# A change to a kernel

A Trainium2 kernel in raw Bass. Each change is traced through the code before it is run; then its result is given, and at the end why.

## The inputs

From the reference program:

~~~python
kernel_name = 'mk_flamingo_gated_d2_seqx_r8_2a051a'
~~~

The reference program's inputs, by name, type and shape:

~~~text
x: float32 [64, 128, 128]
ctx_1024: float32 [64, 77, 128]
mask_BxS2_bf1: bool [64, 77]
g_xattn: float32 [2]
g_ffn: float32 [2]
L0_xattn_Wq: float32 [128, 1024]
L0_xattn_Wk: float32 [128, 1024]
L0_xattn_Wv: float32 [128, 1024]
L0_xattn_Wo: float32 [1024, 128]
L0_xattn_bo: float32 [128]
L0_ffn_W_in: float32 [128, 512]
L0_ffn_b_in: float32 [512]
L0_ffn_W_out: float32 [512, 128]
L0_ffn_b_out: float32 [128]
L1_xattn_Wq: float32 [1024, 128]
L1_xattn_Wkv: float32 [2048, 128]
L1_xattn_Wout: float32 [128, 1024]
L1_xattn_b_out: float32 [128]
L1_ffn_W_fc: float32 [512, 128]
L1_ffn_W_proj: float32 [128, 512]
~~~

## The kernel

This version passes the check below. Parts that the changes do not touch are left out, as marked.

~~~python
from contextlib import ExitStack
import concourse.bass as bass
import concourse.mybir as mybir
F32 = mybir.dt.float32
F32R = mybir.dt.float32r
BF16 = mybir.dt.bfloat16
U8 = mybir.dt.uint8
ALU = mybir.AluOpType
ACT = mybir.ActivationFunctionType
X_AXIS = mybir.AxisListType.X
BATCH, QUERIES, KEYS, CH = 64, 128, 77, 128
HEADS, HEAD_DIM, FF = 16, 64, 512
INNER = HEADS * HEAD_DIM
GROUP = 4
GROUPS = BATCH // GROUP
PAIR = 2 * GROUP
HK = HEADS * KEYS
CHUNKS = -(-HK // 128)
LAST = HK - 128 * (CHUNKS - 1)
# ... lines 20 to 23 left out
TILE_KEYS = 16
TILES = -(-KEYS // TILE_KEYS)
TAIL = KEYS - TILE_KEYS * (TILES - 1)
# ... lines 27 to 33 left out
FC = FF // 128
# ... lines 35 to 38 left out
STEPS, BETA, THRESHOLD = 5, 0.9, 1.0
RANGE, SCALE = 4, 3
def wait(engine, sem, value):
    if not isinstance(value, int) or value > 0:
        engine.wait_ge(sem, value)
def settle(engine, p):
    engine.wait_ge(p["const"], 4)
def keep_busy(nc, p, bank, count):
    for _ in range(count):
        nc.tensor.matmul(bank, p["ident"][:, :], p["ident"][:, :], start=True, stop=True)
# ... lines 49 to 60 left out
def load_x(sp, p, w, g):
    wait(sp, p["x_in"][g % 4], 16 * (g // 4))
    rows = slice(g * GROUP, (g + 1) * GROUP)
    sp.dma_start(p["X"][:, rows, :], w["x"][rows].rearrange("b q d -> q b d")).then_inc(p["x_in"][g % 4], 16)
def context_buffers(nc, s, layer):
    c = {"C": s.enter_context(nc.sbuf_tensor(f"C_{layer}", [KEYPAD, CTX, GROUP, CH], F32)),
         "Chi": s.enter_context(nc.sbuf_tensor(f"Chi_{layer}", [128, CTX, KEYCOLS], F32R)),
         "Clo": s.enter_context(nc.sbuf_tensor(f"Clo_{layer}", [128, CTX, KEYCOLS], F32R)),
         "Vhi": s.enter_context(nc.sbuf_tensor(f"Vhi_{layer}", [128, 2, OCTET], F32R)),
         "Vlo": s.enter_context(nc.sbuf_tensor(f"Vlo_{layer}", [128, 2, OCTET], F32R))}
# ... lines 71 to 77 left out
def turn_context(nc, p, c, bank, g):
    for b in range(GROUP):
        last = nc.tensor.transpose(bank[:, b * KEYPAD:(b + 1) * KEYPAD], c["C"][0:KEYPAD, g % CTX, b, :],
# ... lines 81 to 84 left out
def context_hi(nc, c, bank, g):
    nc.scalar.activation(by_key(c["Chi"][:, g % CTX, :], KEYS), by_key(bank, KEYPAD), ACT.Copy).then_inc(c["chi_out"], 1)
def context_lo(nc, c, bank, g):
    nc.vector.tensor_tensor(by_key(c["Clo"][:, g % CTX, :], KEYS), by_key(bank, KEYPAD),
                            by_key(c["Chi"][:, g % CTX, :], KEYS).bitcast(F32), ALU.subtract).then_inc(c["clo_out"], 1)
# ... lines 90 to 94 left out
        rows = by_key(whole[:, g % CTX, :], KEYS).bitcast(F32)
# ... lines 96 to 103 left out
def places(n, half, odd):
    return slice(8 * half + odd, 8 * half + 8, 2) if n == 0 else slice(2 * odd + half, HEADS, 4)
def fold_weights(nc, p, layer, w, loaded, ctx, ctx_dram):
    turn = "v" if "v" in w["turn"] else "o"
    with ExitStack() as tmp:
# ... lines 109 to 111 left out
        gcol = tmp.enter_context(nc.sbuf_tensor(f"gcol{layer}", [128, 1], F32))
# ... lines 113 to 120 left out
        sem = {n: tmp.enter_context(nc.semaphore(f"{n}_{layer}")) for n in
# ... lines 122 to 145 left out
        def _(pool):
            if layer == 0:
                nc.gpsimd.memset(p["ident"][:, :], 0.0).then_inc(p["const"], 1)
                nc.gpsimd.memset(p["identb"][:, :], 0.0).then_inc(p["const"], 1)
# ... lines 150 to 153 left out
                for m in (p["ident"], p["identb"]):
# ... lines 155 to 159 left out
        def _(pe):
            pe.wait_ge(p["const"], 4)
            spare = ctx_banks[1][:, 0:128]
            if layer == 0:
                keep_busy(nc, p, spare, 14)
# ... lines 165 to 171 left out
            keep_busy(nc, p, spare, 6 if layer == 0 else 2)
            for n in "vo":
                pe.wait_ge(loaded[n], 16)
            for half in range(2):
                pe.wait_ge(sem["turned_out"], half + 1)
                for j in range(4):
                    for odd in range(2):
                        rows = slice(64 * odd, 64 * odd + 64)
# ... lines 180 to 182 left out
            if layer == 1:
                keep_busy(nc, p, spare, 6)
# ... lines 185 to 187 left out
            keep_busy(nc, p, turn_banks[0][:, 0, :], 10)
        @block.scalar
        def _(act):
            act.dma_start(gcol[:, :], w["gate"].partition_broadcast(128)).then_inc(sem["params_in"], 16)
            act.dma_start(borow[:, :], w["bias"].partition_broadcast(128)).then_inc(sem["params_in"], 16)
            for half in range(2):
                act.wait_ge(sem["turned"], half + 1)
                nc.scalar.activation(heads_first[:, 4 * half:4 * half + 4, :], turn_banks[half][:, :, :],
                                     ACT.Copy).then_inc(sem["turned_out"], 1)
            for half in range(2):
                act.wait_ge(sem["folded"], half + 1)
                for odd in range(2):
                    nc.scalar.activation(p["Bhi"][:, places(1, half, odd), :], banks[2 * half + odd][:, :, :],
                                         ACT.Copy).then_inc(sem["hi_done"], 1)
# ... lines 202 to 206 left out
            nc.scalar.activation(p["gate"][:, :], gcol[:, :], ACT.Tanh).then_inc(sem["gate_done"], 1)
        @block.vector
        def _(dve):
            for i in range(CTX):
                nc.vector.memset(ctx["C"][:, i, :, :], 0.0).then_inc(sem["padded"], 1)
            if layer == 1:
                dve.wait_ge(m_in, 16)
                nc.vector.tensor_scalar(MB[:, :, :], M8[:, :].unsqueeze(1).to_broadcast([BATCH, HEADS, KEYS]),
                                        MASKED, -MASKED, ALU.mult, ALU.add).then_inc(bias_made, 1)
            for half in range(2):
# ... lines 217 to 220 left out
                for odd in range(2):
                    dve.wait_ge(sem["hi_done"], 2 * half + odd + 1)
                    heads = places(1, half, odd)
                    nc.vector.tensor_tensor(p["Blo"][:, heads, :], banks[2 * half + odd][:, :, :],
                                            p["Bhi"][:, heads, :].bitcast(F32), ALU.subtract).then_inc(sem["lo_done"], 1)
            dve.wait_ge(sem["gate_done"], 1)
            dve.wait_ge(sem["params_in"], 32)
            nc.vector.tensor_scalar(p["gbias"][:, :], borow[:, :], p["gate"][:, 0:1], None, ALU.mult)
def spiking_buffers(nc, s, G, ST, ctx):
# ... lines 230 to 232 left out
        rows = G[:, half, :, :, :].rearrange("p b h k -> p (b h k)")
        return rows[:, FC * 512 * i:FC * 512 * (i + 1)].rearrange("p (c n) -> p c n", n=512)
    d = {"R": [hidden(1, i) for i in range(2)], "R2": [hidden(0, i) for i in range(2)],
# ... lines 236 to 241 left out
def centre_rows(nc, p, d, rows):
    return nc.gpsimd.tensor_tensor(d["XC"], p["X"][:, rows, :], p["mv"][:, rows, 0:1].to_broadcast([128, GROUP, CH]),
                                   ALU.subtract).then_inc(d["xc_done"], 1)
def normalise_rows(nc, p, d, rows):
    return nc.gpsimd.tensor_tensor(d["XN"], d["XC"], p["rs"][:, rows].unsqueeze(2).to_broadcast([128, GROUP, CH]),
                                   ALU.mult).then_inc(d["xn_done"], 1)
def turn_rows(nc, p, d, bank):
    for b in range(GROUP):
        last = nc.tensor.transpose(bank[:, 128 * b:128 * b + 128], d["XN"][:, b, :], p["ident"][:, :])
    last.then_inc(d["xt_turned"], 1)
def up_chunk(nc, d, w, out, half, c):
    f = slice(128 * c, 128 * c + 128)
# ... lines 254 to 258 left out
def attention(nc, p, layer, ctx, G, ST, ctx_dram, w, loaded, ffn=None, early=None, spiking=None):
    with ExitStack() as s:
        def sb(name, shape, dt=F32):
            return s.enter_context(nc.sbuf_tensor(f"{name}_{layer}", shape, dt))
        def ps(name, shape):
            return s.enter_context(nc.psum_tensor(f"{name}_{layer}", shape, F32))
        def sem(name):
            handle = s.enter_context(nc.semaphore(f"{name}_{layer}"))
            if layer == 0:
                p["spent"].append(handle.num)
            return handle
# ... lines 270 to 283 left out
        RC = sb("RC", [128, 2, HEADS])
# ... lines 285 to 334 left out
        def probabilities(t, n):
# ... lines 336 to 338 left out
            if n < 2:
                e = e.rearrange("p h (t k) -> p t h k", k=TILE_KEYS)
                out = out.rearrange("p (t h k) -> p t h k", h=HEADS, k=TILE_KEYS)
                scale = RC[:, t % 2, :].unsqueeze(1).unsqueeze(3).to_broadcast([128, 2, HEADS, TILE_KEYS])
            else:
                out = out.rearrange("p (h k) -> p h k", k=TAIL)
                scale = RC[:, t % 2, :].unsqueeze(2).to_broadcast([128, HEADS, TAIL])
            return out, e, scale
# ... lines 347 to 349 left out
        def _(sp):
# ... lines 351 to 355 left out
            def fetch(t):
# ... lines 357 to 360 left out
                wait(sp, out_ready, t - VRING + 1)
# ... lines 362 to 405 left out
        def _(pe):
# ... lines 407 to 413 left out
            def make_keys(bank, g, head):
                out, hi, lo = bank[:, 0:KEYCOLS], Chi[:, g % CTX, :], Clo[:, g % CTX, :]
# ... lines 416 to 418 left out
            def make_values(bank, v):
                octet, t, q = v // BLOCKS, v % BLOCKS // QUARTERS, v % QUARTERS
                rows = tile_rows(t)
                out = bank[0:rows, :]
# ... lines 423 to 427 left out
            def turn_weight(n, half):
                step = 2 * "qk".index(n) + half
                pe.wait_ge(loaded[n], 16)
                wait(pe, w_turned_out, step - 1)
# ... lines 432 to 435 left out
            def fold(half):
# ... lines 437 to 441 left out
                for j in range(4):
                    for odd in range(2):
                        rows = slice(64 * odd, 64 * odd + 64)
# ... lines 445 to 452 left out
            for n in range(BLOCKS):
                wait(pe, first_out[n % 2], n // 2 - 1)
# ... lines 455 to 468 left out
            for n in range(BLOCKS, FIRST):
                wait(pe, first_out[n % 2], n // 2 - 1)
# ... lines 471 to 475 left out
            def begin_spiking(t):
                def turn_early(g, bank):
                    pe.wait_ge(early["xn_done"], g + 1)
                    turn_rows(nc, p, early, bank)
                def up(g, c, bank):
                    pe.wait_ge(early["xlo_out"], g + 1)
                    up_chunk(nc, early, spiking, bank[:, :], g % 2, c)
# ... lines 483 to 503 left out
            def slot(t):
# ... lines 505 to 508 left out
                def produce(j):
                    if j < len(todo):
                        kind, which = todo[j]
                        m = MADE[t] + j
                        wait(pe, made_out, m - 1)
# ... lines 514 to 522 left out
                def scores(u):
                    if not cur:
                        return
                    if u == 0 and b == 0:
                        pe.wait_ge(xt_out, group + 1)
                        wait(pe, made_out, MADE[t])
                    wait(pe, shifted, (t - 1) * 3 + u + 1)
# ... lines 530 to 539 left out
                def turn_probs(n):
# ... lines 541 to 543 left out
                    if n < 2:
                        wait(pe, p_out, (t - 1) * 3 + n - 1 if n else (t - 1) * 3)
# ... lines 546 to 556 left out
                def weigh(n):
# ... lines 558 to 560 left out
                    if n == 0:
                        wait(pe, x_done, t - 1)
# ... lines 563 to 576 left out
                if b == 2 and nxt:
                    wait(pe, x_done, t - 1)
                    turn_x(group + 1)
                if b == 3 and cur and group + CTX < GROUPS:
                    wait(pe, x_done, t - 1)
# ... lines 582 to 589 left out
                if layer == 0 and t == 17:
                    pe.wait_ge(x_done, t - 1)
                    pe.wait_ge(f_step, ROUNDED)
                    for c in range(FC):
                        last = nc.tensor.transpose(pO[:, 64 * c:64 * c + 64].bitcast(BF16), WQ[:, c, :], p["identb"][:, :])
# ... lines 595 to 600 left out
                if layer == 0 and not cur:
                    keep_busy(nc, p, pP[0][:, 0:128], 8)
# ... lines 603 to 616 left out
                if not todo:
# ... lines 618 to 621 left out
                    if not cur:
                        keep_busy(nc, p, pP[0][:, 0:128], 12)
# ... lines 624 to 631 left out
        def _(act):
            def x_out(g):
                act.wait_ge(xt_turned, g + 1)
                nc.scalar.activation(XT[:, g % 2, :, :].rearrange("p b q -> p (b q)"), pO[:, :],
                                     ACT.Copy).then_inc(xt_out, 1)
            def keys_out(bank, g, head):
                return nc.scalar.activation(G[0:live, g % 2, :, head, :],
                                            bank[0:live, 0:KEYCOLS].rearrange("p (b k) -> p b k", k=KEYS), ACT.Copy)
            def values_out(bank, v):
                rows = tile_rows(v % BLOCKS // QUARTERS)
                wait(act, sent[v % RING], 16 * (v // RING))
                return nc.scalar.activation(ST[0:rows, v % RING, :], bank[0:rows, :], ACT.Copy)
            def weight_out(n, half):
                act.wait_ge(w_turned, 2 * "qk".index(n) + half + 1)
                nc.scalar.activation(hd[n][:, 4 * half:4 * half + 4, :], pT[half][:, :, :], ACT.Copy).then_inc(w_turned_out, 1)
            def fold_hi(half):
                act.wait_ge(folded, half + 1)
                for odd in range(2):
                    nc.scalar.activation(p["Ahi"][:, places(0, half, odd), :], fold_banks[half][odd], ACT.Copy,
                                         scale=HEAD_DIM ** -0.5).then_inc(ahi_out, 1)
# ... lines 652 to 667 left out
            def early_hi(g, bank):
                act.wait_ge(early["xt_turned"], g + 1)
                nc.scalar.activation(early["Xhi"][g % 2], bank[:, :], ACT.Copy).then_inc(early["xhi_out"], 1)
            def early_hidden(chunks):
                for g, c, bank in chunks:
                    act.wait_ge(sent[c], 16 * sends(OCTETS * BLOCKS, c))
                    wait(act, early["square_done"], (g - 1) * FC + c + 1)
                    act.wait_ge(early["up_ready"], g * FC + c + 1)
                    nc.scalar.activation(ST[:, c, :], bank[:, :], ACT.Relu).then_inc(early["relu_done"], 1)
                for g, c, bank in chunks:
# ... lines 678 to 680 left out
            def slot(t):
# ... lines 682 to 685 left out
                def produced(j):
                    if j < len(todo):
                        kind, which = todo[j]
                        m = MADE[t] + j
                        if b == 0 and j == 0:
                            wait(act, score_ready, t * 3)
# ... lines 692 to 702 left out
                def probs_out(n):
                    if prev:
# ... lines 705 to 707 left out
                        if n == 0:
                            wait(act, out_ready, t - 1)
                        nc.scalar.activation(PT[0:rows, c0:c1, :], pT[n % 2][0:rows, 0:c1 - c0, :],
                                             ACT.Copy).then_inc(p_out, 1)
# ... lines 712 to 721 left out
                if layer == 0 and t == 5:
                    act.wait_ge(f_turned, 1)
                    nc.scalar.activation(WT[:, :, :].rearrange("p c n -> p (c n)"), pO[:, :], ACT.Copy).then_inc(f_copied, 1)
                if layer == 0 and t == 17:
                    act.wait_ge(f_back, 1)
                    nc.scalar.activation(ffn["WIN"][:, :], pO[:, 0:FF // 2].bitcast(BF16), ACT.Copy).then_inc(f_done, 1)
# ... lines 728 to 761 left out
        def _(dve):
            def statistics(g):
                if layer == 0:
                    dve.wait_ge(p["x_in"][g % 4], 16 * (g // 4 + 1))
                for b in range(GROUP):
                    last = nc.vector.bn_stats(BN[:, b, :], p["X"][:, g * GROUP + b, :])
# ... lines 768 to 773 left out
                wait(dve, rs_done, g)
                nc.vector.tensor_scalar(VE[:, :], MV[:, :, 1], EPS, None, ALU.add).then_inc(ve_done, 1)
            def normalise(g):
                dve.wait_ge(rs_done, g + 1)
                wait(dve, xt_turned, g)
                for b in range(GROUP):
                    last = nc.vector.tensor_scalar(XN[:, b, 0:live], p["X"][:, g * GROUP + b, 0:live], MV[:, b, 0:1],
                                                   RS[:, b:b + 1], ALU.subtract, ALU.mult)
                last.then_inc(xn_done, 1)
            def statistics_after(n, first, stop):
                rows = slice(first, stop)
                for t in range(first, stop):
                    last = nc.vector.bn_stats(BN[:, t % GROUP, :], p["X"][:, t, :])
# ... lines 787 to 791 left out
                if layer == 0:
                    nc.vector.tensor_reduce(p["rowmax"][:, rows], p["X"][:, rows, :], X_AXIS, ALU.max)
                dve.wait_ge(mv2_done, n + 1)
                nc.vector.tensor_scalar(p["rs"][:, rows], p["mv"][:, rows, 1], EPS, None, ALU.add).then_inc(ve2_done, 1)
                if layer == 0:
                    nc.vector.tensor_reduce(p["rowmin"][:, rows], p["X"][:, rows, :], X_AXIS, ALU.min)
            if layer == 1:
                nc.vector.memset(XN[:, :, live:CH], 1.0).then_inc(one_done, 1)
            def fold_lo(half):
                for odd in range(2):
                    dve.wait_ge(ahi_out, 2 * half + odd + 1)
                    heads = places(0, half, odd)
                    nc.vector.scalar_tensor_tensor(
                        out=p["Alo"][:, heads, :], in0=fold_banks[half][odd], scalar=HEAD_DIM ** -0.5,
                        in1=p["Ahi"][:, heads, :].bitcast(F32), op0=ALU.mult, op1=ALU.subtract).then_inc(alo_out, 1)
            for n in range(1, BLOCKS, 2):
                dve.wait_ge(first_made, n + 1)
                rows = tile_rows(n // QUARTERS)
                wait(dve, sent[n % RING], 16 * (n // RING))
# ... lines 811 to 827 left out
            def normalise_last(n):
# ... lines 829 to 831 left out
                out, e, scale = probabilities(t, n)
                nc.vector.tensor_tensor(out, e, scale, ALU.mult).then_inc(last_ready, 1)
            def largest_weights():
# ... lines 835 to 844 left out
                nc.vector.tensor_scalar(SC[:, :, :], SC[:, :, :], 127.0, None, ALU.mult).then_inc(f_step, 1)
            def round_weights():
# ... lines 847 to 849 left out
                for c in range(FC):
                    nc.vector.tensor_scalar(WOUT[:, c, :], WOUT[:, c, :], SC[:, 1, c:c + 1], ROUND, ALU.mult, ALU.add)
                for c in range(FC):
                    nc.vector.tensor_scalar(WT[:, c, :], WT[:, c, :], SC[:, 0, c:c + 1], ROUND, ALU.mult, ALU.add)
                nc.vector.drain()
                nc.vector.tensor_scalar(WQ[:, :, :], WT[:, :, :], ROUND, None, ALU.subtract).then_inc(f_step, 1)
            def scale_weights():
                WOUT, inv = ffn["WOUT"], ffn["inv"]
                for c in range(FC):
                    nc.vector.tensor_scalar(WOUT[:, c, :], WOUT[:, c, :], ROUND, inv[:, 1, c:c + 1],
                                            ALU.subtract, ALU.mult)
            def early_lo(g, bank):
                dve.wait_ge(early["xhi_out"], g + 1)
                nc.vector.tensor_tensor(early["Xlo"][g % 2], bank[:, :], early["Xhi"][g % 2].bitcast(F32),
                                        ALU.subtract).then_inc(early["xlo_out"], 1)
            def slot(t):
# ... lines 866 to 875 left out
                def shift(u):
                    if cur:
                        h0, h1 = UNITS[u]
                        if u == 0:
                            wait(dve, prob_ready, (t - 1) * 3)
                        dve.wait_ge(max_done, t * 3 + u + 1)
                        nc.vector.tensor_tensor(E[t % 2][:, h0:h1, :],
                                                pS[u][:, 0:(h1 - h0) * KEYS].rearrange("p (h k) -> p h k", k=KEYS),
                                                MX[:, h0:h1].unsqueeze(2).to_broadcast([128, h1 - h0, KEYS]),
                                                ALU.subtract).then_inc(shifted, 1)
                def residual(n):
                    dve.wait_ge(out_ready, n + 1)
                    dve.wait_ge(xb_done, n // GROUP + 1)
                    row = p["X"][:, n, :]
                    nc.vector.scalar_tensor_tensor(out=row, in0=pO[:, 0:CH], scalar=p["gate"][:, 0:1], in1=row,
                                                   op0=ALU.mult, op1=ALU.add).then_inc(x_done, 1)
# ... lines 892 to 913 left out
                if cur:
                    parts = UNITS if t >= BATCH - GROUP else [(0, HEADS)]
                    for n, (h0, h1) in enumerate(parts):
                        dve.wait_ge(exp_done, t * 3 + (n + 1 if len(parts) == 3 else 3))
                        last = nc.vector.tensor_reduce(SM[:, h0:h1], E[t % 2][:, h0:h1, :], X_AXIS, ALU.add)
# ... lines 919 to 943 left out
        def _(pool):
            def inverse_deviation(g):
                pool.wait_ge(ve_done, g + 1)
                wait(pool, xn_done, g)
                nc.gpsimd.tensor_tensor(RS[:, :], VE[:, :], p["half"][:, 0:GROUP], ALU.pow).then_inc(rs_done, 1)
            def add_bias(g):
                pool.wait_ge(xn_done, g + 1)
                rows = p["X"][:, g * GROUP:(g + 1) * GROUP, :]
                nc.gpsimd.tensor_tensor(rows, rows, p["gbias"][:, :].unsqueeze(1).to_broadcast([128, GROUP, CH]),
                                        ALU.add).then_inc(xb_done, 1)
            def normalise(t, n):
                out, e, scale = probabilities(t, n)
                nc.gpsimd.tensor_tensor(out, e, scale, ALU.mult).then_inc(prob_ready, 1)
            def early_rows(g):
                rows = slice(g * GROUP, (g + 1) * GROUP)
# ... lines 959 to 961 left out
                wait(pool, early["xn_done"], g)
                centre_rows(nc, p, early, rows)
                pool.wait_ge(early["xc_done"], g + 1)
                wait(pool, early["xt_turned"], g)
                normalise_rows(nc, p, early, rows)
            def deviation_after(g):
                rows = slice(g * GROUP, (g + 1) * GROUP)
# ... lines 969 to 972 left out
            if layer == 1:
                pool.wait_ge(loaded["q"], 16)
                body = hd["q"][:, :, 0:CH - 1]
                nc.gpsimd.tensor_tensor(body, body, hd["q"][:, :, CH - 1:CH].to_broadcast([128, INNER_CHUNKS, CH - 1]),
                                        ALU.subtract).then_inc(centred, 1)
# ... lines 978 to 981 left out
            for t in range(BATCH):
# ... lines 983 to 988 left out
                if b == 3 and group + CTX < GROUPS:
                    later = (group + CTX) // 2
                    wait(pool, made, MADE[PAIR * (later - 2)])
                    tile_context(nc, pool, ctx, group + CTX)
                if t < BATCH - 1:
                    pool.wait_ge(recip_done, t + 1)
                    wait(pool, p_turned, (t - 1) * 3)
# ... lines 996 to 1004 left out
def quantised_ffn(nc, p, w, next_w, next_loaded, spiking):
    with ExitStack() as s:
        def sb(name, shape, dt=F32):
            return s.enter_context(nc.sbuf_tensor(name, shape, dt))
        def sem(name):
            return s.enter_context(nc.semaphore("f0_" + name))
# ... lines 1011 to 1021 left out
        gate = sb("gate_f0", [128, 1])
# ... lines 1023 to 1037 left out
        pU = [s.enter_context(nc.psum_tensor(f"u_pu{i}", [128, 512], F32)) for i in range(FC)]
        pF = s.enter_context(nc.psum_tensor("pF", [128, 512], F32))
        pP = s.enter_context(nc.psum_tensor("pP", [128, 512], F32))
        pD = pU[0:2]
# ... lines 1042 to 1050 left out
        def _(sp):
            sp.dma_start(gcol[:, :], w["gate"].partition_broadcast(128)).then_inc(gate_in, 16)
# ... lines 1053 to 1059 left out
        def _(pool):
            def normalise(g):
                half, rows = g % 2, slice(g * GROUP, (g + 1) * GROUP)
                if g >= 2:
                    pool.wait_ge(xq_ready, g - 1)
                nc.gpsimd.tensor_tensor(XN[half], p["X"][:, rows, :], p["mv"][:, rows, 0:1].to_broadcast([128, GROUP, CH]),
                                        ALU.subtract).then_inc(centred, 1)
                pool.wait_ge(centred, g + 1)
                nc.gpsimd.tensor_tensor(XN[half], XN[half], p["rs"][:, rows].unsqueeze(2).to_broadcast([128, GROUP, CH]),
                                        ALU.mult).then_inc(xn_ready, 1)
# ... lines 1070 to 1074 left out
            for g in range(GROUPS):
                rows = p["X"][:, g * GROUP:(g + 1) * GROUP, :]
                nc.gpsimd.tensor_tensor(rows, rows, gbias[:, :].unsqueeze(1).to_broadcast([128, GROUP, CH]),
                                        ALU.add).then_inc(biased, 1)
        @block.tensor
        def _(pe):
# ... lines 1081 to 1089 left out
            keep_busy(nc, p, spare, 9)
            pe.wait_ge(step_, RANGE)
            across(0)
            keep_busy(nc, p, spare, 4)
            turn(0)
            for g in range(GROUPS):
# ... lines 1096 to 1099 left out
                for c in range(FC):
                    wait(pe, gelu_done, g * FC + c - FC + 1)
                    f = slice(128 * c, 128 * c + 128)
                    nc.tensor.matmul(pU[c][:, :], WIN[:, f], HI[g % 2], start=True, stop=False)
                    nc.tensor.matmul(pU[c][:, :], WIN[:, f], LO[g % 2], start=False, stop=True).then_inc(up_ready, 1)
                if g == 1:
                    pe.wait_ge(raw_in, 32)
                    for c in range(FC):
                        n = slice(128 * c, 128 * c + 128)
# ... lines 1109 to 1112 left out
            keep_busy(nc, p, spare, 19)
            pe.wait_ge(step_, RANGE + SCALE + 1)
            across(1)
            keep_busy(nc, p, spare, 12)
            for g in range(GROUPS):
# ... lines 1118 to 1121 left out
                for b in range(GROUP):
                    if g == 0:
                        pe.wait_ge(hq_ready, b + 1)
                    n = slice(128 * b, 128 * b + 128)
# ... lines 1126 to 1130 left out
        def _(act):
            def high(g):
# ... lines 1133 to 1135 left out
                nc.scalar.activation(HI[g % 2], pX[g % 2][:, :], ACT.Copy, bias=-ROUND).then_inc(hi_out, 1)
            act.wait_ge(gate_in, 16)
            nc.scalar.activation(gate[:, :], gcol[:, :], ACT.Tanh).then_inc(tanh, 1)
# ... lines 1139 to 1142 left out
            for g in range(GROUPS):
                if g + 1 < GROUPS:
                    high(g + 1)
                for c in range(FC):
                    act.wait_ge(up_ready, g * FC + c + 1)
                    nc.scalar.activation(HID[:, g, c, :], pU[c][:, :], ACT.Gelu, bias=b_in[:, c:c + 1],
                                         scale=in_scale[:, c:c + 1]).then_inc(gelu_done, 1)
            act.wait_ge(raw_turned, 1)
            nc.scalar.activation(spiking["Fhi"][:, :], pF[:, :], ACT.Copy).then_inc(fhi_out, 1)
            nc.scalar.activation(spiking["WP"][:, :, :].rearrange("p c d -> p (c d)"), pP[:, :], ACT.Copy)
        @block.vector
        def _(dve):
# ... lines 1155 to 1159 left out
            def scale_from(s):
                done(nc.vector.tensor_reduce(s[:, 1:2], pX[0][:, 0:128], X_AXIS, ALU.max))
                done(nc.vector.tensor_scalar(s[:, 1:2], s[:, 1:2], 1e-8, 1.0 / 32767.0, ALU.max, ALU.mult))
                done(nc.vector.reciprocal(s[:, 0:1], s[:, 1:2]))
            def quantise(g):
                dve.wait_ge(xn_ready, g + 1)
                wait(dve, xq_turned, g - 1)
                nc.vector.tensor_scalar(XQ[g % 2], XN[g % 2], sx[:, 0:1], ROUND, ALU.mult, ALU.add).then_inc(xq_ready, 1)
            def low(g):
# ... lines 1169 to 1171 left out
                nc.vector.scalar_tensor_tensor(out=LO[g % 2], in0=pX[g % 2][:, :], scalar=ROUND, in1=HI[g % 2],
                                               op0=ALU.subtract, op1=ALU.subtract).then_inc(lo_out, 1)
# ... lines 1174 to 1177 left out
            nc.vector.tensor_tensor(up[:, :], p["rowmax"][:, :], p["mv"][:, :, 0], ALU.subtract)
            done(nc.vector.tensor_tensor(down[:, :], p["mv"][:, :, 0], p["rowmin"][:, :], ALU.subtract))
            done(nc.vector.tensor_tensor(up[:, :], up[:, :], down[:, :], ALU.max))
            done(nc.vector.tensor_tensor(up[:, :], up[:, :], p["rs"][:, :], ALU.mult))
# ... lines 1182 to 1185 left out
            nc.vector.tensor_scalar(in_scale[:, :], inv[:, 0, :], sx[:, 1:2], None, ALU.mult).then_inc(scaled, 1)
# ... lines 1187 to 1190 left out
            nc.vector.tensor_scalar(gbias[:, :], brow[:, :], gate[:, 0:1], None, ALU.mult).then_inc(gbias_made, 1)
# ... lines 1192 to 1207 left out
            for b in range(GROUP):
                n = slice(128 * b, 128 * b + 128)
                nc.vector.tensor_scalar(HQ[0][:, :, n], HID[:, 0, :, n], sh[:, 0:1], ROUND,
                                        ALU.mult, ALU.add).then_inc(added, 1)
                dve.wait_ge(added, b + 2)
                nc.vector.tensor_scalar(HQ[0][:, :, n], HQ[0][:, :, n], ROUND, None, ALU.subtract).then_inc(hq_ready, 1)
            def quantise_hidden(g):
                if g >= 2:
                    dve.wait_ge(down_ready, g - 1)
                nc.vector.tensor_scalar(HQ[g % 2][:, :, :], HID[:, g, :, :], sh[:, 0:1], ROUND,
                                        ALU.mult, ALU.add).then_inc(added, 1)
                dve.wait_ge(added, GROUP + g + 1)
                nc.vector.tensor_scalar(HQ[g % 2][:, :, :], HQ[g % 2][:, :, :], ROUND, None,
                                        ALU.subtract).then_inc(hq_ready, 1)
            def residual(g):
                dve.wait_ge(down_ready, g + 1)
                dve.wait_ge(biased, g + 1)
                rows = p["X"][:, g * GROUP:(g + 1) * GROUP, :].rearrange("p b d -> p (b d)")
                nc.vector.scalar_tensor_tensor(out=rows, in0=pD[g % 2][:, :], scalar=small[:, 0:1], in1=rows,
                                               op0=ALU.mult, op1=ALU.add).then_inc(x_done, 1)
            quantise_hidden(1)
            done(nc.vector.tensor_scalar(small[:, :], sh[:, 1:2], gate[:, 0:1], None, ALU.mult))
            for g in range(2, GROUPS):
                residual(g - 2)
                quantise_hidden(g)
            residual(GROUPS - 2)
            dve.wait_ge(fhi_out, 1)
            nc.vector.tensor_tensor(spiking["Flo"][:, :], pF[:, :], spiking["Fhi"][:, :].bitcast(F32), ALU.subtract)
            residual(GROUPS - 1)
def spiking_ffn(nc, p, w, out_dram, d):
    with ExitStack() as s:
        def sb(name, shape, dt=F32):
            return s.enter_context(nc.sbuf_tensor("s_" + name, shape, dt))
        def ps(name, shape):
            return s.enter_context(nc.psum_tensor("s_" + name, shape, F32))
        def sem(name):
            return s.enter_context(nc.semaphore("s_" + name))
        Fhi, Flo, WP = w["Fhi"], w["Flo"], w["WP"]
        gcol, gate = sb("gcol", [128, 1]), sb("gate", [128, 1])
        Xhi, Xlo, R, R2 = (d[n] for n in ("Xhi", "Xlo", "R", "R2"))
        Y = [sb(f"Y{i}", [128, 512]) for i in range(2)]
        LEAK = [sb(f"LEAK{i}", [128, 512]) for i in range(2)]
        MEM = [sb(f"MEM{i}", [128, 512]) for i in range(2)]
        SPK = sb("SPK", [128, 2, STEPS, 512], BF16)
        O = [sb(f"O{i}", [128, GROUP, CH]) for i in range(2)]
        pX = ps("pX", [128, 512])
        pU = [ps(f"pU{i}", [128, 512]) for i in range(FC)]
        pY = [ps(f"pY{i}", [128, 512]) for i in range(2)]
        pC = ps("pC", [128, 512])
        in_gate, tanh = sem("in_gate"), sem("tanh")
        xc_done, xn_done, xt_turned, xhi_out, xlo_out, up_ready, relu_done, square_done = (d[n] for n in (
            "xc_done", "xn_done", "xt_turned", "xhi_out", "xlo_out", "up_ready", "relu_done", "square_done"))
# ... lines 1260 to 1265 stand in the diff
        AHEAD = 4
        LOOPED = (GROUPS - AHEAD) // 2
        def run(engine, step):
            for half in range(2):
                step(half, half, 0)
            with engine.Fori(1, LOOPED) as i:
                for half in range(2):
                    step(i * 2 + half, half, i)
# ... lines 1274 to 1279 stand in the diff
        def _(sp):
# ... lines 1281 to 1287 stand in the diff
            for half in range(2):
                sp.wait_ge(stored[half], 16 * (GROUPS // 2))
        @block.tensor
        def _(pe):
            def turn(g):
                pe.wait_ge(xn_done, g + 1)
                wait(pe, xlo_out, g)
                turn_rows(nc, p, d, pX)
            def up(g, half):
                pe.wait_ge(xhi_out, g + 1)
                pe.wait_ge(xlo_out, g + 1)
                for c in range(FC):
                    wait(pe, relu_done, g * FC + (c + 1 - FC))
                    up_chunk(nc, d, w, pU[c][:, :], half, c)
            def down(g, half, i):
                pe.wait_ge(square_done, (g + 1) * FC)
                if has(g, -2):
                    pe.wait_ge(leaked[half], i * LATER)
                    pe.wait_ge(y_out, g - 1)
                for b in range(GROUP):
                    for c in range(FC):
                        last = nc.tensor.matmul(pY[half][:, 128 * b:128 * b + 128],
                                                R2[half][:, c, 128 * b:128 * b + 128], WP[:, c, :],
# ... lines 1311 to 1321 stand in the diff
                if has(g, -2):
                    count(g + (-2), half, i + (-1))
                if has(g, 2):
                    up(g + 2, half)
# ... lines 1326 to 1334 stand in the diff
            def x_hi(g, half):
                act.wait_ge(xt_turned, g + 1)
                if has(g, -2):
                    act.wait_ge(up_ready, (g - 1) * FC)
                nc.scalar.activation(Xhi[half][:, :], pX[:, :], ACT.Copy).then_inc(xhi_out, 1)
            def hidden(g, half):
                for c in range(FC + 1):
                    if c < FC:
                        act.wait_ge(up_ready, g * FC + (c + 1))
                        if c == 0 and has(g, -2):
                            act.wait_ge(square_done, (g - 1) * FC)
                        nc.scalar.activation(R[half][:, c, :], pU[c][:, :], ACT.Relu).then_inc(relu_done, 1)
                    if c > 0:
                        act.wait_ge(relu_done, g * FC + c)
                        if c == 1 and has(g, -2):
                            act.wait_ge(y_ready, g - 1)
                        nc.scalar.activation(R2[half][:, c - 1, :], R[half][:, c - 1, :],
                                             ACT.Square).then_inc(square_done, 1)
            act.wait_ge(in_gate, 16)
            nc.scalar.activation(gate[:, :], gcol[:, :], ACT.Tanh).then_inc(tanh, 1)
            def step(g, half, i):
                act.wait_ge(y_ready, g + 1)
                if has(g, -2):
                    act.wait_ge(spiked[half], i * STEPS + (1 - STEPS))
                    act.wait_ge(leaked[half], i * LATER + (1 - LATER))
                nc.scalar.activation(Y[half][:, :], pY[half][:, :], ACT.Copy).then_inc(y_out, 1)
                if has(g, 2):
                    hidden(g + 2, half)
# ... lines 1363 to 1368 stand in the diff
                dve.wait_ge(xhi_out, g + 1)
                if has(g, -2):
                    dve.wait_ge(up_ready, (g - 1) * FC)
                nc.vector.tensor_tensor(Xlo[half][:, :], pX[:, :], Xhi[half][:, :].bitcast(F32),
                                        ALU.subtract).then_inc(xlo_out, 1)
            def stage(g, half, i, k):
                if k == 0:
                    dve.wait_ge(y_out, g + 1)
                    mem = Y[half]
                else:
                    dve.wait_ge(mem_done[half], i * LATER + k)
                    mem = MEM[half]
                if k < LATER:
                    nc.vector.scalar_tensor_tensor(out=LEAK[half][:, :], in0=mem[:, :], scalar=BETA,
                                                   in1=pY[half][:, :], op0=ALU.mult, op1=ALU.add
                                                   ).then_inc(leaked[half], 1)
                if k == 0 and has(g, -2):
                    dve.wait_ge(counted, g - 1)
                nc.vector.tensor_scalar(SPK[:, half, k, :], mem[:, :], THRESHOLD, None, ALU.is_gt
                                        ).then_inc(spiked[half], 1)
            def store(g, half, i):
                dve.wait_ge(counted, g + 1)
                if has(g, -2):
                    dve.wait_ge(stored[half], i * 16)
                nc.vector.scalar_tensor_tensor(
                    out=O[half][:, :, :].rearrange("p b d -> p (b d)"), in0=pC[:, :], scalar=gate[:, 0:1],
# ... lines 1395 to 1403 stand in the diff
                if has(g, -2):
                    store(g + (-2), half, i + (-1))
                stage(g, half, i, 1)
                if has(g, -1):
                    stage(g + (-1), 1 - half, before, 4)
                stage(g, half, i, 2)
# ... lines 1410 to 1420 stand in the diff
                wait(pool, xn_done, g)
                centre_rows(nc, p, d, bass.ds(g * GROUP, GROUP))
            def normalise(g):
                pool.wait_ge(xc_done, g + 1)
                wait(pool, xt_turned, g)
                normalise_rows(nc, p, d, bass.ds(g * GROUP, GROUP))
            def reset(g, half, i, k):
                pool.wait_ge(leaked[half], i * LATER + (k + 1))
                pool.wait_ge(spiked[half], i * STEPS + (k + 1))
                nc.gpsimd.tensor_tensor(MEM[half][:, :], LEAK[half][:, :], SPK[:, half, k, :],
                                        ALU.subtract).then_inc(mem_done[half], 1)
            centre(3)
            normalise(3)
            last_rows = slice(BATCH - GROUP, BATCH)
            nc.gpsimd.tensor_tensor(p["rs"][:, last_rows], p["rs"][:, last_rows], p["half"][:, 0:GROUP], ALU.pow
                                    ).then_inc(last_rs, 1)
# ... lines 1437 to 1442 stand in the diff
                reset(g, half, i, 1)
                if has(g, 4):
                    centre(g + 4)
                reset(g, half, i, 2)
# ... lines 1447 to 1453 stand in the diff
            return s.enter_context(nc.sbuf_tensor(name, shape, dt))
        p = {
            "X": sb("X", [128, BATCH, CH]), "ident": sb("ident", [128, 128]), "identb": sb("identb", [128, 128], BF16),
            "ones": sb("ones", [1, 128]), "tick": sb("tick", [128, 1]), "rs": sb("rs_after", [128, BATCH]), "onesb": sb("onesb", [1, 128], BF16), "half": sb("half", [128, GROUP]),
            "gate": sb("gate", [128, 1]), "gbias": sb("gbias", [128, CH]), "mv": sb("mv", [128, BATCH, 2]),
            "rowmax": sb("rowmax", [128, BATCH]), "rowmin": sb("rowmin", [128, BATCH]),
            "x_in": [s.enter_context(nc.semaphore(f"x_in{c}")) for c in range(4)],
            "stored": [s.enter_context(nc.semaphore(f"stored{i}")) for i in range(2)],
            "const": s.enter_context(nc.semaphore("const")),
        }
        p["work"] = sb("work", [128, 4 * INNER])
        w = ({"q": a["L0_xattn_Wq"], "k": a["L0_xattn_Wk"], "v": a["L0_xattn_Wv"], "o": a["L0_xattn_Wo"],
              "turn": "qkv", "bias": a["L0_xattn_bo"], "gate": a["g_xattn"][0:1], "x": a["x"]},
             {"q": a["L1_xattn_Wq"], "k": a["L1_xattn_Wkv"][0:INNER], "v": a["L1_xattn_Wkv"][INNER:2 * INNER],
              "o": a["L1_xattn_Wout"], "turn": "o", "bias": a["L1_xattn_b_out"], "gate": a["g_xattn"][1:2],
              "mask": a["mask_BxS2_bf1"]})
        loaded = [{n: s.enter_context(nc.semaphore(f"w_{n}_{layer}")) for n in "qkvo"} for layer in range(2)]
        p["spent"] = []
        p["bias"] = nc.dram_tensor("bias", (BATCH, HK), F32, kind="Internal").ap()
        p["bias_sent"] = s.enter_context(nc.semaphore("bias_sent"))
        p["values"] = nc.dram_tensor("values", (2, TILES, HEADS // 2, 128, 2 * CH), F32, kind="Internal").ap()
        def folded(layer, ffn=None, spiking=None):
            with ExitStack() as f:
                for n in ("Ahi", "Alo", "Bhi", "Blo"):
                    p[n] = f.enter_context(nc.sbuf_tensor(f"{n}{layer}", [128, HEADS, 128], F32R))
                ctx = context_buffers(nc, f, layer)
                fold_weights(nc, p, layer, w[layer], loaded[layer], ctx, a["ctx_1024"])
                G = f.enter_context(nc.sbuf_tensor(f"G_{layer}", [128, 2, GROUP, HEADS, KEYS], F32))
                ST = f.enter_context(nc.sbuf_tensor(f"ST_{layer}", [128, RING, 512], F32))
                early = spiking_buffers(nc, f, G, ST, ctx) if layer == 1 else None
                attention(nc, p, layer, ctx, G, ST, a["ctx_1024"], w[layer], loaded[layer], ffn, early, spiking)
                if layer == 1:
                    spiking_ffn(nc, p, spiking, out, early)
        spiking = {"W_fc": a["L1_ffn_W_fc"], "W_proj": a["L1_ffn_W_proj"], "gate": a["g_ffn"][1:2],
                   "Fhi": sb("Fhi", [128, FF], F32R), "Flo": sb("Flo", [128, FF], F32R),
                   "WP": sb("WP", [128, FC, CH])}
        with ExitStack() as f:
            ffn = {"W_in": a["L0_ffn_W_in"], "b_in": a["L0_ffn_b_in"], "W_out": a["L0_ffn_W_out"],
                   "b_out": a["L0_ffn_b_out"], "gate": a["g_ffn"][0:1],
                   "WIN": f.enter_context(nc.sbuf_tensor("WIN", [128, FF], BF16)),
                   "WOUT": f.enter_context(nc.sbuf_tensor("WOUT", [128, FC, CH], F32)),
                   "inv": f.enter_context(nc.sbuf_tensor("inv", [128, 2, FC], F32))}
# ... lines 1496 to 1515 left out
~~~

## The check

Each version is built for the chip and then run in the instruction-level simulator with its race detector on. The run must end, and the outputs must be finite and agree with the reference within bounds. A version can fail by a data race, a semaphore race, a deadlock, NaN or inf, wrong values, a read of memory that it has not written, or a refusal by the build. The simulator fills memory that was never written with NaN and refuses most reads of bytes that still belong to an earlier tile.

## Change 1, to the kernel above

~~~diff
--- before.py
+++ after.py
@@ -1260,6 +1260,9 @@
         y_ready, y_out, o_ready = (sem(n) for n in ("y_ready", "y_out", "o_ready"))
         leaked, mem_done, spiked = ([sem(f"{n}{i}") for i in range(2)] for n in ("leaked", "mem_done", "spiked"))
         counted, last_rs = sem("counted"), sem("last_rs")
+        gate_ready, turned_done, weighted, o_late, o_last = (sem(n) for n in (
+            "gate_ready", "turned_done", "weighted", "o_late", "o_last"))
+        LAST = GROUPS - 1
         stored = p["stored"]
         block = s.enter_context(nc.Block())
         LATER = STEPS - 1
@@ -1274,6 +1277,8 @@
             for i in range(LOOPED, GROUPS // 2):
                 for half in range(2):
                     step(2 * i + half, half, i)
+        def count_bank(g):
+            return pU[g - (LAST - 1)] if isinstance(g, int) and g >= LAST - 1 else pC
         def has(g, n):
             return not isinstance(g, int) or 0 <= g + n < GROUPS
         @block.sync
@@ -1281,7 +1286,13 @@
             sp.dma_start(gcol[:, :], w["gate"].partition_broadcast(128)).then_inc(in_gate, 16)
             def step(g, half, i):
                 settle(sp, p)
-                sp.wait_ge(o_ready, g + 1)
+                if isinstance(g, int) and g >= LAST - 2:
+                    if g == LAST:
+                        sp.wait_ge(o_last, 1)
+                    else:
+                        sp.wait_ge(o_late, g - (LAST - 3))
+                else:
+                    sp.wait_ge(o_ready, g + 1)
                 sp.dma_start(out_dram[bass.ds(g * GROUP, GROUP)].rearrange("b q d -> q b d"),
                              O[half][:, :, :]).then_inc(stored[half], 16)
             run(sp, step)
@@ -1311,11 +1322,17 @@
                                                 start=c == 0, stop=c == FC - 1)
                 last.then_inc(y_ready, 1)
             def count(g, half, i):
-                wait(pe, o_ready, g)
-                pe.wait_ge(spiked[half], (i + 1) * STEPS)
+                bank = count_bank(g)
+                if not (isinstance(g, int) and g >= LAST - 1):
+                    wait(pe, o_ready, g)
+                    pe.wait_ge(spiked[half], (i + 1) * STEPS)
                 for k in range(STEPS):
-                    last = nc.tensor.matmul(pC[:, :], p["identb"][:, :], SPK[:, half, k, :], start=k == 0,
+                    if isinstance(g, int) and g >= LAST - 1:
+                        pe.wait_ge(spiked[half], i * STEPS + k + 1)
+                    last = nc.tensor.matmul(bank[:, :], p["identb"][:, :], SPK[:, half, k, :], start=k == 0,
                                             stop=k == LATER)
+                    if isinstance(g, int) and g == LAST and k < LATER:
+                        keep_busy(nc, p, pU[3][:, 0:128], 4)
                 last.then_inc(counted, 1)
             def step(g, half, i):
                 down(g, half, i)
@@ -1326,9 +1343,9 @@
                 if has(g, 3):
                     turn(g + 3)
             run(pe, step)
-            keep_busy(nc, p, pU[0][:, 0:128], 18)
+            keep_busy(nc, p, pU[3][:, 0:128], 14)
             count(GROUPS - 2, 0, GROUPS // 2 - 1)
-            keep_busy(nc, p, pU[0][:, 0:128], 16)
+            keep_busy(nc, p, pU[3][:, 0:128], 4)
             count(GROUPS - 1, 1, GROUPS // 2 - 1)
         @block.scalar
         def _(act):
@@ -1363,6 +1380,11 @@
                 if has(g, 3):
                     x_hi(g + 3, 1 - half)
             run(act, step)
+            act.wait_ge(gate_ready, 1)
+            for g in (LAST - 2, LAST - 1):
+                act.wait_ge(counted, g + 1)
+                nc.scalar.activation(R[0][:, g - (LAST - 2), :], count_bank(g)[:, :], ACT.Copy,
+                                     scale=gate[:, 0:1]).then_inc(weighted, 1)
         @block.vector
         def _(dve):
             def x_lo(g, half):
@@ -1395,9 +1417,34 @@
                     in1=p["X"][:, bass.ds(g * GROUP, GROUP), :].rearrange("p b d -> p (b d)"),
                     op0=ALU.mult, op1=ALU.add).then_inc(o_ready, 1)
             dve.wait_ge(tanh, 1)
-            nc.vector.tensor_scalar(gate[:, :], gate[:, :], 1.0 / STEPS, None, ALU.mult)
+            nc.vector.tensor_scalar(gate[:, :], gate[:, :], 1.0 / STEPS, None, ALU.mult).then_inc(gate_ready, 1)
+            def turned_stage(k):
+                i, src, out = LAST // 2, (MEM[1] if k % 2 else Y[1]), (Y[1] if k % 2 else MEM[1])
+                sign, compare = (-1.0, ALU.is_lt) if k else (1.0, ALU.is_gt)
+                if k == 0:
+                    dve.wait_ge(y_out, GROUPS)
+                else:
+                    dve.wait_ge(turned_done, k)
+                if k < LATER:
+                    nc.vector.scalar_tensor_tensor(out=LEAK[1][:, :], in0=src[:, :], scalar=sign * BETA, in1=pY[1][:, :],
+                                                   op0=ALU.mult, op1=ALU.add).then_inc(leaked[1], 1)
+                if k == 0:
+                    dve.wait_ge(counted, LAST - 1)
+                nc.vector.tensor_scalar(SPK[:, 1, k, :], src[:, :], sign * THRESHOLD, None, compare).then_inc(spiked[1], 1)
+                if k < LATER:
+                    dve.wait_ge(leaked[1], i * LATER + k + 1)
+                    nc.vector.scalar_tensor_tensor(out=out[:, :], in0=src[:, :], scalar=sign * THRESHOLD, in1=LEAK[1][:, :],
+                                                   op0=compare, op1=ALU.subtract).then_inc(turned_done, 1)
             def step(g, half, i):
                 before = i if half else i + (-1)
+                if isinstance(g, int) and g == LAST:
+                    turned_stage(0)
+                    stage(LAST - 1, 0, i, 3)
+                    turned_stage(1)
+                    stage(LAST - 1, 0, i, 4)
+                    for k in range(2, STEPS):
+                        turned_stage(k)
+                    return
                 stage(g, half, i, 0)
                 if has(g, -1):
                     stage(g + (-1), 1 - half, before, 3)
@@ -1410,11 +1457,12 @@
                 if has(g, 3):
                     x_lo(g + 3, 1 - half)
             run(dve, step)
-            last = GROUPS // 2 - 1
-            stage(GROUPS - 1, 1, last, 3)
-            stage(GROUPS - 1, 1, last, 4)
-            store(GROUPS - 2, 0, last)
-            store(GROUPS - 1, 1, last)
+            dve.wait_ge(counted, GROUPS)
+            dve.wait_ge(stored[1], 16 * (GROUPS // 2 - 1))
+            nc.vector.scalar_tensor_tensor(
+                out=O[1][:, :, :].rearrange("p b d -> p (b d)"), in0=count_bank(LAST)[:, :], scalar=gate[:, 0:1],
+                in1=p["X"][:, LAST * GROUP:BATCH, :].rearrange("p b d -> p (b d)"),
+                op0=ALU.mult, op1=ALU.add).then_inc(o_last, 1)
         @block.gpsimd
         def _(pool):
             def centre(g):
@@ -1437,6 +1485,9 @@
             pool.wait_ge(last_rs, 1)
             def step(g, half, i):
                 before = i if half else i + (-1)
+                if isinstance(g, int) and g == LAST:
+                    reset(LAST - 1, 0, i, 3)
+                    return
                 reset(g, half, i, 0)
                 if has(g, -1):
                     reset(g + (-1), 1 - half, before, 3)
@@ -1447,7 +1498,12 @@
                 if has(g, 4):
                     normalise(g + 4)
             run(pool, step)
-            reset(GROUPS - 1, 1, GROUPS // 2 - 1, 3)
+            for g in (LAST - 2, LAST - 1):
+                half, rows = g % 2, slice(g * GROUP, (g + 1) * GROUP)
+                pool.wait_ge(weighted, g - (LAST - 3))
+                pool.wait_ge(stored[half], 16 * (g // 2))
+                nc.gpsimd.tensor_tensor(O[half][:, :, :].rearrange("p b d -> p (b d)"), R[0][:, g - (LAST - 2), :],
+                                        p["X"][:, rows, :].rearrange("p b d -> p (b d)"), ALU.add).then_inc(o_late, 1)
 def program(nc, a, out):
     with ExitStack() as s:
         def sb(name, shape, dt=F32):
~~~

### Trace

1. Hunks in order.
 - Adds semaphores `gate_ready`, `turned_done`, `weighted`, `o_late`, `o_last`, and a local `LAST = 15` (GROUPS = 64/4 = 16).
 - Adds `count_bank`: groups 14 and 15 use `pU[0]` and `pU[1]`, others `pC`.
 - SP: groups 13 and 14 wait on `o_late`, 15 on `o_last`.
 - PE: `count` waits per step for 14 and 15, and busy matmuls move to `pU[3]`.
 - ACT: a tail scales the counts of 13 and 14 into `R[0]`.
 - DVE: gate increment, `turned_stage`, a special step 15, a new tail for group 15.
 - Pool: step 15 is cut to one reset; a tail writes `O` for 13 and 14.

2. Trips. `AHEAD = 4`, `LOOPED = 6`: 0 and 1 are static, the loop starts at i = 1, and 12 to 15 are static with i = 6, 7. The special tests need an `int`, so looped trips keep the old path. Step 15 has i = 7, half = 1. `LAST` is local to this function and its closures, so the module's `LAST` elsewhere is untouched.

3. Which groups are stored, and by whom? DVE `step(g)` calls `store(g-2)`; the last is step 14, storing 12. That makes 13 increments of `o_ready`. Step 15 returns before a store of 13. SP at 12 waits `o_ready` 13, reached. At 13 it waits `o_late` 13-12 = 1, at 14 it waits 2, at 15 `o_last` 1. Pool gives two, DVE one. Each group is stored once.

4. PE `count(13)` runs in PE step 15 and waits `o_ready` 13 and `spiked[1]` 35. `store(12)` and `stage(13,1,6,4)` both lie in DVE step 14, before the new wait `dve.wait_ge(counted, LAST - 1)` = 14. PE `down(15)` needs `square_done` 64, `leaked[1]` 28 and `y_out` 14, none from DVE step 15. Then `y_ready` 16 lets ACT make `y_out` 16, which starts `turned_stage(0)`. No cycle here.

5. Can `count(14)` overwrite `pU[0]` while Relu reads it? PE step 15 has already passed `square_done` 64. The last Square waits `relu_done` 60+4 = 64, so all Relu reads of group 15 are complete. This covers `pU[0]`, `pU[1]` and the busy bank `pU[3]`. `up` does not run after group 15. Busy matmuls inside the sum of group 15 have start=True, but the Trainium skill's PSUM page limits that clear to the written bank, and `pU[3]` is not `pU[1]`. The sum survives.

6. Per-step waits. Group 14: `spiked[0]` 35+k+1, from 36 to 40. Group 15: `spiked[1]` 36 to 40. DVE step 14 gives 36 to 38 for group 14 and step 15 gives 39, 40. `turned_stage` increments `spiked[1]` five times. One engine increments each, so every threshold has one meaning.

7. DVE step 15 order: turned 0, stage(14,3), turned 1, stage(14,4), turned 2 to 4. stage(14,3) waits `mem_done[0]` 28+3 = 31, made by Pool step 14's reset k=2. It gives `leaked[0]` 32 and `spiked[0]` 39. Pool step 15's `reset(LAST - 1, 0, i, 3)` waits exactly 32 and 39 and makes `mem_done[0]` 32, which stage(14,4) awaits. The counts close. Removed Pool resets for 15 leave `mem_done[1]` at 28; its only later consumers would be `stage` calls on 15, which are gone.

8. Is `MEM[1]` free when `turned_stage(0)` writes it? The last Pool write is reset(13, k=3), `mem_done[1]` 28, awaited in stage(13,4). The last DVE read is that stage's spike compare, `spiked[1]` 35. `counted` 14 comes from a PE count that waited for `spiked[1]` 35, and DVE waits for it before the write. It also frees `SPK[:, 1]`. `LEAK[1]`: its last Pool reader ended with `mem_done[1]` 28. All three are ordered.

9. Ping-pong: k=0 reads `Y[1]`, writes `MEM[1]`; k=1 the reverse; k=2 again `Y[1]` to `MEM[1]`; k=3 back; k=4 reads `Y[1]`. From k=1 on, each read waits `turned_done` k, set by the writer. The read of `LEAK[1]` waits `leaked[1]` 28+k+1; with 28 earlier increments k=0 needs 29, just made. Overwriting `LEAK[1]` at k+1 follows `turned_done` k+1, set by its reader. Is the compare's read of the old source done before that source is overwritten at k+1? The skill's VectorE queue is strict FIFO, but issue order alone is not completion order. The overwrite follows a wait on `turned_done`, and that increment belongs to an instruction after the compare. By then the compare has consumed its source.

10. Arithmetic. k=0: LEAK = 0.9Y + p, output (Y>1) - LEAK, which is minus the next membrane. k≥1: scalar -0.9 on the negated membrane restores 0.9·mem + p; `is_lt` with -1 is mem > 1; output is again (spike) - LEAK. k=2 and k=4 also use sign -1 because k is nonzero. Negation is exact in fp32, so spikes match the old form. Each `scalar_tensor_tensor` has at most one PSUM input, `pY[1]`; the other uses SBUF only.

11. `pY[1]` as a bank: ACT's copy is done at `y_out` 16, and PE does not write it afterwards. `pY[0]` in stage(14,3) is likewise idle on PE and ACT. ACT reads `pC` after `counted` 14, and PE never writes `pC` again; it reads `pU[0]` after 15, and PE then uses `pU[1]` and `pU[3]`. DVE reads `pU[1]` after `counted` 16. No bank is shared at one time.

12. ACT's target `R[0]`: group 14's Square reads it in ACT step 12. PE `down(14)` waits `square_done` 60 before `y_ready` 15, awaited by ACT step 14, so the slots are free. Group 15 uses `R[1]`. The slots 0 and 1 are [128, 512], written before Pool's `weighted` 1 and 2. Gate scaling on DVE is awaited by `gate_ready` 1, and nothing alters gate later. Is a pointer scale legal on Copy? The skill says an activation takes scale as an immediate or a [128,1] pointer; the source is PSUM fp32 and the output is SBUF. A Copy-specific builder restriction is not shown; this is a small residue.

13. `O`. Pool for 13: `stored[1]` 96, groups 1 to 11, six stores. For 14: `stored[0]` 112, groups 0 to 12, seven. DVE for 15: `stored[1]` 112, including group 13. Each next DMA on the semaphore is issued only after the awaited value frees its writer, so no two in-flight DMAs share the count. Pool operands `R[0]`, `X` and `O` are all SBUF, 512 wide, as GpSimd requires. SP takes 13, then 14, then 15: Pool 13 needs only DMA 11, and DVE 15 needs DMA 13. No cycle.

14. Tail values: `R[0]` = gate/5 times count, plus `X`, equals the old store apart from rounding, for 13 from `pC` and 14 from `pU[0]`. SP's last waits of 128 on each `stored` are met by eight stores each. New semaphores number five and no SBUF is added; the full semaphore total cannot be formed from the printed lines.

15. Weighing. No fault was found. The riskiest new access is DVE's write of `MEM[1]` in `turned_stage(0)`, formerly Pool's job; `dve.wait_ge(counted, LAST - 1)` closes it through PE's wait for `spiked[1]` 35. The next is reuse of `pU[0]` and `pU[1]`, closed by `square_done` 64. What remains is builder acceptance of the pointer scale on Copy. The forecast is a pass.

Verdict before the run: it passes the check (chance of passing: 88 in 100).

### Result

The version passed the check. It also gave the right result on a Trainium2 chip.

## Why change 1 passed

A near version failed with a data race:

~~~text
PsumBankConflict: PSUM bank conflict (core 0): Activation READ(s_pU0) and the earlier PE WRITE(s_pU0) both use PSUM bank 1, partitions 0-31, and nothing orders them: the earlier instruction is PE instruction #6997 and engine Activation is only synchronized with PE instructions through #6987.
Prior Instruction I-21445 :  PE Matmult out=[dt.float32@s_pU0_set:[[512, 128], [1, 128]]] in=[dt.float32@ident_set:[[128, 128], [1, 128]], dt.float32@ident_set:[[128, 128], [1, 128]]] start_tensor_calc=True stop_tensor_calc=True tile_size=(128, 128) tile_position=(0, 0) 
[cut]
~~~

From that version to this one:

~~~diff
--- before.py
+++ after.py
@@ -1332,4 +1332,6 @@
                     last = nc.tensor.matmul(bank[:, :], p["identb"][:, :], SPK[:, half, k, :], start=k == 0,
                                             stop=k == LATER)
+                    if isinstance(g, int) and g == LAST and k < LATER:
+                        keep_busy(nc, p, pU[3][:, 0:128], 4)
                 last.then_inc(counted, 1)
             def step(g, half, i):
@@ -1342,7 +1344,7 @@
                     turn(g + 3)
             run(pe, step)
-            keep_busy(nc, p, pU[0][:, 0:128], 18)
+            keep_busy(nc, p, pU[3][:, 0:128], 14)
             count(GROUPS - 2, 0, GROUPS // 2 - 1)
-            keep_busy(nc, p, pU[0][:, 0:128], 16)
+            keep_busy(nc, p, pU[3][:, 0:128], 4)
             count(GROUPS - 1, 1, GROUPS // 2 - 1)
         @block.scalar
~~~

The easiest break was in the PSUM bank of group 14's count. `count_bank` puts that sum in `pU[0]`, and Activation reads it after `act.wait_ge(counted, g + 1)`, that is `counted` 15. The last matmul of `count(GROUPS - 2, ...)` supplies that value, and PE then goes straight on to its filler with no wait on Activation.

Here the filler is `keep_busy(nc, p, pU[3][:, 0:128], 4)`, and group 15 sums in `pU[1]`. PE therefore never touches `pU[0]` again. The filler inside group 15's sum also writes only `pU[3]`.

The near version had `keep_busy(nc, p, pU[0][:, 0:128], 16)` at that place. Its message shows a PE matmul with `ident` as both inputs writing `s_pU0` as #6997, while Activation is synchronized only through #6987. #6987 is likely the matmul that raised `counted` to 15, and #6997 one of the 16 fillers after it.

The deciding rule comes from the message and the Trainium skill's PSUM page alike: two engines must not touch one bank in the same partitions without an order between them. The other filler, before `count(GROUPS - 2, ...)`, is ordered before `counted` 15 and is not the likely pair.

The trace in hindsight. The forecast was right. Step 11 decided it: Activation reads `pU[0]` after `counted` 15 "and PE then uses `pU[1]` and `pU[3]`". That is exactly what the near version broke. Step 5 supplies the earlier half, with `square_done` 64 freeing the banks from Relu. 

Step 15 ranked the `MEM[1]` write as the riskiest access and reuse of `pU[0]` and `pU[1]` second, closing the latter by `square_done` 64. The failing pair lies after that point, where only step 11's bank choice protects.

The result settles two open doubts: step 12's pointer scale on Copy, which the build accepts, and step 14's semaphore total, which could not be formed from the printed lines.

To carry over. When an accumulator moves to a reused PSUM bank that another engine will read, check every later PE write, filler matmuls included, against that reader's wait. A filler placed after the signalling matmul needs a bank (or at least a quadrant) that no other engine still reads, or an order behind that reader.
